# A change to a kernel

A Trainium2 kernel in Tile for eight cores. Each change is traced through the code before it is run; then its result is given, and at the end why.

## The inputs

From the reference program:

~~~python
kernel_name = 'mk_adj_resnorm_d2_adj_r2_957858'
~~~

The reference program's inputs, by name, type and shape, before any split over the cores:

~~~text
x: bfloat16 [16, 512, 512]
adj: bfloat16 [16, 512, 512]
L0_gnn_router_w: bfloat16 [512, 4]
L0_gnn_router_b: bfloat16 [4]
L0_gnn_expert_w: bfloat16 [4, 512, 512]
L0_gnn_bn_gamma: bfloat16 [4, 512]
L0_gnn_bn_beta: bfloat16 [4, 512]
L1_gnn_Wq: bfloat16 [512, 512]
L1_gnn_Wk: bfloat16 [512, 512]
L1_gnn_Wv: bfloat16 [512, 512]
L1_gnn_Wo: bfloat16 [512, 512]
~~~

## The kernel

This version passes the check below.

~~~python
import contextlib
from collections import deque
import numpy as np
import concourse.bass as bass
from concourse import mybir
from concourse.kernels.custom_comms.operand import get_peer_info
from concourse.libnrt import ArmIdentity
F32 = mybir.dt.float32
BF16 = mybir.dt.bfloat16
I32 = mybir.dt.int32
AF = mybir.ActivationFunctionType
ALU = mybir.AluOpType
AX = mybir.AxisListType
PE = mybir.EngineType.PE
POOL = mybir.EngineType.Pool
ACT = mybir.EngineType.Activation
DVE = mybir.EngineType.DVE
SP = mybir.EngineType.SP
NB = 2
N = 512
D = 512
T = 4
NE = 4
NH = 16
HD = 32
BN_EPS = 1e-5
LN_EPS = 1e-5
GROUPS = [list(range(8))]
def input_shard_spec():
    return {
        "x": (("core_a", "core_b", "hbm"), None, None),
        "adj": (("core_a", "core_b", "hbm"), None, None),
    }
def kernel(tc, ins, outs):
    nc = tc.nc
    x, adj, out = ins["x"], ins["adj"], outs[0]
    pid = nc.sync.partition_id()
    ident_np = np.eye(128, dtype=np.float32)
    sel_np = np.zeros((128, 16), np.float32)
    for p in range(128):
        sel_np[p, p % 8] = 1.0
    sel_np[0:8, 8] = 1.0
    sel_np[8:16, 9] = 1.0
    sel_np[:, 10:14] = np.arange(4)[None, :]
    ident_d = nc.inline_tensor(ident_np, "ident_f32")
    sel_d = nc.inline_tensor(sel_np, "sel_f32")
    pa_of = {}
    for k in range(128):
        a = ArmIdentity(k, n=128)
        pa_of[a.logical] = a.pa
    with contextlib.ExitStack() as st:
        cp = st.enter_context(tc.sbuf_pool(name="const", bufs=1))
        wp = st.enter_context(tc.sbuf_pool(name="work", bufs=1))
        pp = st.enter_context(tc.sbuf_pool(name="probs", bufs=2))
        sp = st.enter_context(tc.sbuf_pool(name="small", bufs=2))
        ps = st.enter_context(tc.psum_pool(name="ps", bufs=5))
        po = st.enter_context(tc.psum_pool(name="po", bufs=2))
        pf = st.enter_context(tc.psum_pool(name="pf", bufs=1))
        def bank(dt=F32):
            return ps.tile([128, 512 if dt == F32 else 1024], dt, name="s", tag="s")
        def olbank(dt=F32):
            return po.tile([128, 512 if dt == F32 else 1024], dt, name="ol", tag="ol")
        def fbank():
            return pf.tile([128, 512], F32, name="f", tag="f")
        st.enter_context(tc.manual_schedule(engines={PE, ACT, DVE, SP}))
        nc.scalar.preload_act_table_set("natural_log_exp_and_others")
        xn = [wp.tile([128, T, D], BF16, name=f"xn{b}", tag=f"A{b}") for b in range(NB)]
        an = [wp.tile([128, T, N], BF16, name=f"an{b}", tag=f"B{b}") for b in range(NB)]
        identf = cp.tile([128, 128], F32, name="identf")
        self32 = cp.tile([128, 16], F32, name="self32")
        rwb = cp.tile([128, T, NE], BF16, name="rwb")
        rbb = cp.tile([128, NE], BF16, name="rbb")
        gb = cp.tile([32, 128], BF16, name="gb")
        wraw = {}
        nc.scalar.dma_start(out=identf[:], in_=ident_d[:, :])
        for b in range(NB):
            xv = x[b].rearrange("(t p) d -> p t d", p=128)
            av_ = adj[b].rearrange("(t p) m -> p t m", p=128)
            if b == 0:
                for i in range(2):
                    nc.sync.dma_start(out=xn[b][:, 2 * i : 2 * i + 2, :], in_=xv[:, 2 * i : 2 * i + 2, :])
                for i in range(2):
                    nc.sync.dma_start(out=an[b][:, 2 * i : 2 * i + 2, :], in_=av_[:, 2 * i : 2 * i + 2, :])
            else:
                nc.sync.dma_start(out=xn[b][:], in_=xv)
                nc.sync.dma_start(out=an[b][:], in_=av_)
        nc.scalar.dma_start(out=rwb[:], in_=ins["L0_gnn_router_w"][:, :].rearrange("(t p) e -> p t e", p=128))
        nc.scalar.dma_start(out=rbb[:], in_=ins["L0_gnn_router_b"][:].partition_broadcast(128))
        nc.gpsimd.dma_start(out=self32[:], in_=sel_d[:, :])
        nc.gpsimd.dma_start(out=gb[0:16, :], in_=ins["L0_gnn_bn_gamma"][:, :].rearrange("e (t k) -> (e t) k", k=128))
        nc.gpsimd.dma_start(out=gb[16:32, :], in_=ins["L0_gnn_bn_beta"][:, :].rearrange("e (t k) -> (e t) k", k=128))
        warm = cp.tile([128, 512], BF16, name="warm")
        nc.vector.memset(warm[:], 0.0)
        def warm_pe(n):
            w = olbank()
            for _ in range(n):
                nc.tensor.matmul(w[:], lhsT=warm[:, 0:128], rhs=warm[:], start=True, stop=True)
        warm_pe(9)
        ones_f = cp.tile([128, 128], F32, name="ones_f")
        nc.vector.memset(ones_f[:], 1.0)
        ones32 = cp.tile([128, 32], BF16, name="ones32")
        nc.vector.memset(ones32[:], 1.0)
        eps = cp.tile([128, 1], F32, name="eps")
        nc.vector.memset(eps[:], LN_EPS)
        identb = cp.tile([128, 128], BF16, name="identb")
        nc.vector.tensor_copy(identb[:], identf[:])
        rwf = cp.tile([128, T, NE], F32, name="rwf")
        nc.vector.tensor_copy(rwf[:], rwb[:])
        def rsqrt_eps(dst, src):
            nc.scalar.activation(dst, src, AF.Ln, bias=eps[:])
            nc.scalar.activation(dst, dst, AF.Exp, scale=-0.5)
        xT = [wp.tile([128, T, N], BF16, name=f"xT{b}", tag=f"X{b}") for b in range(NB)]
        aT = [wp.tile([128, T, N], BF16, name=f"aT{b}", tag=f"D{b}") for b in range(NB)]
        eT = [wp.tile([128, T, N], BF16, name=f"eT{b}") for b in range(NB)]
        oT = [wp.tile([128, T, N], F32, name=f"oT{b}", tag=f"Z{b}") for b in range(NB)]
        tT = [wp.tile([128, T, N], BF16, name=f"tT{b}", tag=f"F{b}") for b in range(NB)]
        wsel = [wp.tile([128, T, D], BF16, name=f"wsel{b}", tag=f"C{b}") for b in range(NB)]
        ST = cp.tile([128, NB, T, 2], F32, name="ST")
        xs = cp.tile([128, NB, T], F32, name="xs")
        sc = cp.tile([1, NB, NE], F32, name="sc")
        oh1 = cp.tile([1, NB, NE], F32, name="oh1")
        oh = cp.tile([128, NB, NE], F32, name="oh")
        idx = cp.tile([1, NB], I32, name="idx")
        iota = self32[:, 10:14]
        def transpose4(src, outs_, t_outer):
            order = [(t, h) for t in range(T) for h in range(T)] if t_outer else [(t, h) for h in range(T) for t in range(T)]
            for t, h in order:
                nc.tensor.transpose(
                    outs_[h][:, t * 128 : (t + 1) * 128], src[:, t, h * 128 : (h + 1) * 128], identb[:]
                )
        def x_transpose(b):
            tps = [bank(BF16) for _ in range(T)]
            transpose4(xn[b], tps, b == 0)
            for h in range(T):
                nc.scalar.activation(xT[b][:, h, :], tps[h][:, 0:512], AF.Copy, accum_out=xs[:, b, h : h + 1])
        def adj_transpose(b):
            tps = [bank(BF16), olbank(BF16), olbank(BF16), bank(BF16)]
            transpose4(an[b], tps, b == 0)
            for m in range(T):
                nc.vector.tensor_copy(aT[b][:, m, :], tps[m][:, 0:512])
        def route(b):
            spm = fbank()
            for h in range(T):
                nc.tensor.matmul(
                    spm[0:1, 0:NE], lhsT=xs[:, b, h : h + 1], rhs=rwf[:, h, :], start=h == 0, stop=h == T - 1,
                )
            nc.vector.scalar_tensor_tensor(
                sc[:, b, :], spm[0:1, 0:NE], 1.0 / N, rbb[0:1, :], op0=ALU.mult, op1=ALU.add
            )
            mx = sp.tile([1, 1], F32, name="mx")
            nc.vector.tensor_reduce(mx[:], sc[:, b, :], axis=AX.X, op=ALU.max)
            pen = sp.tile([1, NE], F32, name="pen")
            nc.vector.tensor_scalar(pen[:], sc[:, b, :], mx[:], 4.0, op0=ALU.is_lt, op1=ALU.mult)
            nc.vector.tensor_tensor(pen[:], pen[:], iota[0:1, :], op=ALU.add)
            mi = sp.tile([1, 1], F32, name="mi")
            nc.vector.tensor_reduce(mi[:], pen[:], axis=AX.X, op=ALU.min)
            nc.vector.tensor_scalar_min(mi[:], mi[:], 3.0)
            nc.vector.tensor_copy(idx[:, b : b + 1], mi[:])
            nc.vector.tensor_scalar(oh1[:, b, :], iota[0:1, :], mi[:], None, op0=ALU.is_equal)
            ev = nc.sync.value_load(idx[0:1, b : b + 1], min_val=0, max_val=NE - 1)
            nc.sync.dma_start(
                out=wsel[b][:],
                in_=ins["L0_gnn_expert_w"][bass.ds(ev, 1), :, :].rearrange("e (t p) k -> p (e t) k", p=128),
            )
        def agg(b, extra_dve=None):
            for h in range(T):
                tps = bank()
                for m in range(T):
                    nc.tensor.matmul(
                        tps[:], lhsT=xn[b][:, m, h * 128 : (h + 1) * 128], rhs=aT[b][:, m, :],
                        start=m == 0, stop=m == T - 1,
                    )
                nc.vector.tensor_copy(tT[b][:, h, :], tps[:])
                if extra_dve:
                    extra_dve(h)
        def expert(b, extra_act=None, extra_dve=None):
            for k in range(T):
                ops = bank()
                for h in range(T):
                    nc.tensor.matmul(
                        ops[:], lhsT=wsel[b][:, h, k * 128 : (k + 1) * 128], rhs=tT[b][:, h, :],
                        start=h == 0, stop=h == T - 1,
                    )
                nc.scalar.activation(oT[b][:, k, :], ops[:], AF.Copy)
                bs = sp.tile([128, 6], F32, name="bs")
                nc.vector.bn_stats(bs[:], oT[b][:, k, :])
                nc.vector.bn_aggr(ST[:, b, k, :], bs[:])
                if extra_act:
                    extra_act(k)
                if extra_dve:
                    extra_dve(k)
        rsw = {w: cp.tile([128, T], F32, name=f"rs{w}") for w in ("Wq", "Wk", "Wv")}
        def row_mean(w, t):
            junk = sp.tile([128, D], BF16, name="junk")
            nc.scalar.activation(junk[:], wraw[w][:, t, :], AF.Copy, scale=1.0 / D, accum_out=rsw[w][:, t : t + 1])
        def center(w, t):
            nc.vector.tensor_scalar(wraw[w][:, t, :], wraw[w][:, t, :], rsw[w][:, t : t + 1], None, op0=ALU.subtract)
        def load_w(w):
            wraw[w] = wp.tile([128, T, D], BF16, name=f"raw{w}", tag=f"R{w}")
            nc.sync.dma_start(out=wraw[w][:], in_=ins[f"L1_gnn_{w}"][:, :].rearrange("(t p) h -> p t h", p=128))
        x_transpose(0)
        adj_transpose(0)
        route(0)
        agg(0)
        load_w("Wq")
        x_transpose(1)
        adj_transpose(1)
        route(1)
        for w in ("Wk", "Wv", "Wo"):
            load_w(w)
        ohp = fbank()
        nc.tensor.matmul(
            ohp[:, 0 : NB * NE], lhsT=ones_f[0:1, :], rhs=oh1[:].rearrange("p b e -> p (b e)"), start=True, stop=True
        )
        nc.vector.tensor_copy(oh[:].rearrange("p b e -> p (b e)"), ohp[:, 0 : NB * NE])
        ohs = cp.tile([16, NE], F32, name="ohs")
        nc.vector.tensor_scalar(ohs[:], oh[0:16, 0, :], self32[0:16, 8:9], None, op0=ALU.mult)
        nc.vector.scalar_tensor_tensor(ohs[:], oh[0:16, 1, :], self32[0:16, 9:10], ohs[:], op0=ALU.mult, op1=ALU.add)
        oha = cp.tile([128, NE], F32, name="oha")
        with tc.collective(replica_groups=GROUPS, shared_outs=[oha[:]], sems=1) as cc:
            (recv,) = cc.sems
            inc = cc.remote_dma_broadcast_einops(oha[:], ohs[:], remote_sem=recv, repeat="R p f -> S (R p) f")
            cc.wait_inc(recv, inc, acquire=[oha[:]])
        expert(0, extra_act=lambda k: row_mean("Wq", k))
        for t in range(T):
            row_mean("Wk", t)
        nc.scalar.activation(eT[0][:], aT[0][:], AF.Exp, scale=2.0)
        agg(1, extra_dve=lambda h: center("Wq", h))
        expert(1, extra_act=lambda k: row_mean("Wv", k), extra_dve=lambda k: center("Wk", k))
        sq = cp.tile([128, NB, T], F32, name="sq")
        nc.vector.tensor_tensor(sq[:], ST[:, :, :, 0], ST[:, :, :, 0], op=ALU.mult)
        nc.vector.tensor_tensor(ST[:, :, :, 1], ST[:, :, :, 1], sq[:], op=ALU.add)
        sps = fbank()
        nc.tensor.transpose(sps[0:16, 0:128], ST[:].rearrange("p b t s -> p (b t s)"), identf[:])
        stm = cp.tile([16, 128], F32, name="stm")
        nc.vector.tensor_copy(stm[:], sps[0:16, 0:128])
        sta = cp.tile([128, 128], F32, name="sta")
        with tc.collective(replica_groups=GROUPS, shared_outs=[sta[:]], sems=1) as cc:
            (recv,) = cc.sems
            inc = cc.remote_dma_broadcast_einops(sta[:], stm[:], remote_sem=recv, repeat="R p f -> S (R p) f")
            cc.wait_inc(recv, inc, acquire=[sta[:]])
        wT = {w: wp.tile([128, T, D], BF16, name=f"wT{w}") for w in ("Wq", "Wk", "Wv", "Wo")}
        def transpose_w(w):
            for h in range(T):
                tp = bank(BF16)
                for t in range(T):
                    nc.tensor.transpose(tp[:, t * 128 : (t + 1) * 128], wraw[w][:, t, h * 128 : (h + 1) * 128], identb[:])
                if h % 2:
                    nc.scalar.activation(wT[w][:, h, :], tp[:, 0:512], AF.Copy)
                else:
                    nc.vector.tensor_copy(wT[w][:, h, :], tp[:, 0:512])
        transpose_w("Wk")
        match = cp.tile([128, NB], F32, name="match")
        mtmp = cp.tile([128, NB, NE], F32, name="mtmp")
        nc.vector.tensor_tensor(
            mtmp[:], oh[:], oha[:].unsqueeze(1).to_broadcast([128, NB, NE]), op=ALU.mult
        )
        nc.vector.tensor_reduce(match[:], mtmp[:], axis=AX.X, op=ALU.add)
        cps = olbank()
        nc.tensor.matmul(cps[:, 0:NB], lhsT=ones_f[:], rhs=match[:], start=True, stop=True)
        gps = olbank(BF16)
        nc.tensor.transpose(gps[:, 0:32], gb[:], identb[0:32, 0:32])
        transpose_w("Wq")
        cnt = cp.tile([128, NB], F32, name="cnt")
        rcnt = cp.tile([128, NB], F32, name="rcnt")
        nc.vector.tensor_scalar(cnt[:], cps[:, 0:NB], 0.125, 1.0 / N, op0=ALU.mult, op1=ALU.max)
        nc.vector.reciprocal(rcnt[:], cnt[:])
        nc.vector.tensor_tensor(match[:], match[:], rcnt[:], op=ALU.mult)
        selm = cp.tile([128, NB, 8], F32, name="selm")
        nc.vector.tensor_tensor(
            selm[:], match[:].unsqueeze(2).to_broadcast([128, NB, 8]),
            self32[:, 0:8].unsqueeze(1).to_broadcast([128, NB, 8]), op=ALU.mult,
        )
        gbT = cp.tile([128, 2, NE, T], F32, name="gbT")
        nc.vector.tensor_copy(gbT[:], gps[:, 0:32].rearrange("p (a e t) -> p a e t", a=2, e=NE))
        gsel = cp.tile([128, 2, NB, T], F32, name="gsel")
        for b in range(NB):
            gtmp = sp.tile([128, 2, T, NE], F32, name="gtmp")
            nc.vector.tensor_tensor(
                gtmp[:],
                gbT[:].rearrange("p a e t -> p a t e"),
                oh[:, b, :].unsqueeze(1).unsqueeze(1).to_broadcast([128, 2, T, NE]),
                op=ALU.mult,
            )
            nc.vector.tensor_reduce(gsel[:, :, b, :], gtmp[:], axis=AX.X, op=ALU.add)
        nc.scalar.activation(eT[1][:], aT[1][:], AF.Exp, scale=2.0)
        pst = fbank()
        nc.tensor.matmul(pst[:, 0:16], lhsT=sta[:], rhs=selm[:].rearrange("p b c -> p (b c)"), start=True, stop=True)
        mv = pst[:, 0:16].rearrange("p (b t s) -> p b t s", b=NB, s=2)
        m2 = cp.tile([128, NB, T], F32, name="m2")
        mean = cp.tile([128, NB, T], F32, name="mean")
        nc.vector.tensor_copy(mean[:], mv[:, :, :, 0])
        nc.vector.tensor_tensor(m2[:], mean[:], mean[:], op=ALU.mult)
        nc.vector.tensor_tensor(m2[:], mv[:, :, :, 1], m2[:], op=ALU.subtract)
        av = cp.tile([128, NB, T], F32, name="av")
        bv = cp.tile([128, NB, T], F32, name="bv")
        rsqrt_eps(av[:], m2[:])
        nc.vector.tensor_tensor(av[:], av[:], gsel[:, 0], op=ALU.mult)
        nc.vector.tensor_tensor(bv[:], mean[:], av[:], op=ALU.mult)
        nc.vector.tensor_tensor(bv[:], gsel[:, 1], bv[:], op=ALU.subtract)
        for t in range(T):
            center("Wv", t)
        transpose_w("Wv")
        transpose_w("Wo")
        G = [[wp.tile([128, 7, 2, D], BF16, name=f"G{b}{h}") for h in range(2)] for b in range(NB)]
        ob = [wp.tile([128, T, D], BF16, name=f"ob{b}", tag=["RWv", "RWo"][b]) for b in range(NB)]
        oTn = [wp.tile([128, T, N], BF16, name=f"oTn{b}", tag=["RWq", "RWk"][b]) for b in range(NB)]
        zT = [wp.tile([128, T, N], BF16, name=f"zT{b}", tag=f"F{b}") for b in range(NB)]
        zs = [wp.tile([128, T, N], BF16, name=f"zs{b}", tag=f"C{b}") for b in range(NB)]
        qT = [wp.tile([128, T, N], BF16, name=f"qT{b}", tag=f"A{b}") for b in range(NB)]
        kT = [wp.tile([128, T, N], BF16, name=f"kT{b}", tag=f"B{b}") for b in range(NB)]
        V = [wp.tile([128, T, D], BF16, name=f"V{b}", tag=f"D{b}") for b in range(NB)]
        rstd = [cp.tile([128, T], F32, name=f"rstd{b}") for b in range(NB)]
        rbc = [wp.tile([128, N], F32, name=f"rbc{b}") for b in range(NB)]
        zq = {}
        ys = {}
        def y_tile(b, k):
            y = ys[b, k] = sp.tile([128, N], BF16, name="y", bufs=4)
            nc.scalar.activation(y[:], oT[b][:, k, :], AF.Relu, scale=av[:, b, k : k + 1], bias=bv[:, b, k : k + 1])
        def z_tile(b, k, eng):
            if k == 0:
                zq[b] = wp.tile([128, T, N], BF16, name=f"zq{b}", tag="zq")
            nc.vector.tensor_tensor(zT[b][:, k, :], ys.pop((b, k))[:], xT[b][:, k, :], op=ALU.add)
            eng.tensor_tensor(zq[b][:, k, :], zT[b][:, k, :], zT[b][:, k, :], op=ALU.mult)
        def stats_mm(b, f, ks=range(T)):
            for k in ks:
                for t in range(T):
                    for i, src in enumerate((zT[b], zq[b])):
                        nc.tensor.matmul(
                            f[:, 2 * t + i : 2 * t + i + 1], lhsT=src[:, k, t * 128 : (t + 1) * 128],
                            rhs=ones32[:, 0:1], start=k == 0 and t == 0 and i == 0,
                            stop=k == T - 1 and t == T - 1 and i == 1,
                        )
        mzs, vzs = {}, {}
        def stats_dve(b, f):
            mz = mzs[b] = cp.tile([128, T, 2], F32, name=f"mz{b}")
            nc.vector.tensor_scalar(mz[:].rearrange("p t i -> p (t i)"), f[:, 0 : 2 * T], 1.0 / D, None, op0=ALU.mult)
            vz = vzs[b] = cp.tile([128, T], F32, name=f"vz{b}")
            nc.vector.tensor_tensor(vz[:], mz[:, :, 0], mz[:, :, 0], op=ALU.mult)
            nc.vector.tensor_tensor(vz[:], mz[:, :, 1], vz[:], op=ALU.subtract)
        def stats_act(b):
            rsqrt_eps(rstd[b][:], vzs[b][:])
        def bcast_mm(b, f):
            for t in range(T):
                nc.tensor.matmul(
                    f[:, t * 128 : (t + 1) * 128], lhsT=rstd[b][:, t : t + 1].to_broadcast([128, 128]), rhs=identf[:],
                    start=True, stop=True,
                )
        def bcast_post(b, f):
            nc.vector.tensor_copy(rbc[b][:], f[:])
        def zscale(b):
            for k in range(T):
                nc.gpsimd.tensor_tensor(zs[b][:, k, :], zT[b][:, k, :], rbc[b][:], op=ALU.mult)
        def qk_mm(b, d, w, f):
            for h in range(T):
                nc.tensor.matmul(
                    f[:], lhsT=wT[w][:, h, d * 128 : (d + 1) * 128], rhs=zT[b][:, h, :], start=h == 0, stop=h == T - 1
                )
        def qk_post(b, d, w, f):
            dst = qT if w == "Wq" else kT
            nc.vector.tensor_tensor(dst[b][:, d, :], f[:], rbc[b][:], op=ALU.mult)
        def v_mm(b, t, f):
            for h in range(T):
                nc.tensor.matmul(
                    f[:], lhsT=zT[b][:, h, t * 128 : (t + 1) * 128], rhs=wT["Wv"][:, h, :], start=h == 0, stop=h == T - 1
                )
        def v_post(b, t, f):
            nc.vector.tensor_scalar(V[b][:, t, :], f[:], rstd[b][:, t : t + 1], None, op0=ALU.mult)
        def wo_mm(b, t, f, ds=range(T), first=True, last=True):
            for d in ds:
                nc.tensor.matmul(
                    f[:], lhsT=oTn[b][:, d, t * 128 : (t + 1) * 128], rhs=wT["Wo"][:, d, :],
                    start=first and d == ds[0], stop=False if not last else d == ds[-1],
                )
        def res_mm(b, t, f):
            for k in range(T):
                nc.tensor.matmul(
                    f[:, k * 128 : (k + 1) * 128], lhsT=zs[b][:, k, t * 128 : (t + 1) * 128], rhs=identb[:],
                    start=k == 0, stop=False,
                )
        lnv = {}
        def ln_copy(b, t, f):
            z2 = lnv[b, t] = sp.tile([128, D], F32, name="z2"), sp.tile([128, 3], F32, name="mvt")
            nc.vector.tensor_copy(z2[0][:], f[:])
        def ln_stats(b, t, src=None):
            z2, mvt = lnv[b, t]
            bs = sp.tile([128, 6], F32, name="lbs")
            nc.vector.bn_stats(bs[:], z2[:])
            nc.vector.bn_aggr(mvt[:, 0:2], bs[:])
        def ln_act(b, t):
            mvt = lnv[b, t][1]
            rsqrt_eps(mvt[:, 2:3], mvt[:, 1:2])
        def ln_out(b, t):
            z2, mvt = lnv.pop((b, t))
            nc.vector.tensor_scalar(
                ob[b][:, t, :], z2[:], mvt[:, 0:1], mvt[:, 2:3], op0=ALU.subtract, op1=ALU.mult
            )
        outv = out[:, :, :].rearrange("(r b) (t p) c -> b p r t c", b=NB, p=128)
        def send(b, half, cc):
            recv = cc.sems[2 * b + half]
            g = G[b][half]
            t0 = 2 * half
            for arm in tc.SwitchCoreId([POOL], n=128):
                r = arm.logical % 8
                base = arm.logical - r
                root = pa_of[base]
                if r == 0:
                    total = 0
                    for s in range(1, 8):
                        total += get_peer_info(pa_of[base + s], root).peer_dma_mask.bit_count()
                    cc.wait_entry_barrier(synchronizes=[g[:]])
                    cc.wait_inc(recv, total, acquire=[g[:]])
                else:
                    info = get_peer_info(arm.pa, root)
                    cc.remote_dma(
                        g[:, r - 1].rearrange("p t c -> p (t c)"),
                        ob[b][:, t0 : t0 + 2, :].rearrange("p t c -> p (t c)"),
                        remote_sem=recv, pid=info.peer_pid, routing_id=info.peer_routing_id,
                        dma_engine_mask=info.peer_dma_mask,
                    )
            nc.sync.dma_start(out=outv[b, :, 0, t0 : t0 + 2], in_=ob[b][:, t0 : t0 + 2, :], cond=pid == 0)
            for r in range(1, 8):
                nc.sync.dma_start(out=outv[b, :, r, t0 : t0 + 2], in_=g[:, r - 1], cond=pid == 0)
        units = deque()
        early, dve_jobs, act_jobs = {}, {}, {}
        def unit(mm, dve):
            units.append((mm, dve))
        def run_pe(g):
            if units:
                mm, dve = units.popleft()
                f = fbank()
                mm(f)
                early.setdefault(g + 1, []).append(lambda: dve(f, g + 1))
        def run(jobs, g):
            for fn in jobs.pop(g, []):
                fn()
        def qk_unit(b, d, w):
            unit(lambda f: qk_mm(b, d, w, f), lambda f, g: qk_post(b, d, w, f))
        def v_unit(b, t):
            unit(lambda f: v_mm(b, t, f), lambda f, g: v_post(b, t, f))
        def wo_unit(b, t, cc):
            def mm(f):
                res_mm(b, t, f)
                wo_mm(b, t, f, first=False)
            def post(f, g):
                ln_copy(b, t, f)
                dve_jobs.setdefault(g, []).append(lambda: ln_stats(b, t))
                act_jobs.setdefault(g + 1, []).append(lambda: ln_act(b, t))
                def finish():
                    ln_out(b, t)
                    if t % 2:
                        send(b, t // 2, cc)
                dve_jobs.setdefault(g + 1, []).append(finish)
            unit(mm, post)
        groups = [(b, half, q, mp) for b in range(NB) for half in range(2) for q in range(T) for mp in range(2)]
        p2s, ols = {}, {}
        def scores(g):
            b, half, q, mp = groups[g]
            n0 = half * 256
            tiles = [bank() for _ in range(4)]
            for mi in range(2):
                m = 2 * mp + mi
                for j in range(4):
                    nc.tensor.matmul(
                        tiles[j][:, mi * 256 : mi * 256 + 256],
                        lhsT=kT[b][32 * j : 32 * j + 32, q, m * 128 : (m + 1) * 128],
                        rhs=qT[b][32 * j : 32 * j + 32, q, n0 : n0 + 256],
                        start=True, stop=True,
                    )
            p = pp.tile([128, 4, 2, 256], BF16, name="p", bufs=2)
            p2 = pp.tile([128, 4, 2, 256], BF16, name="p2", bufs=3)
            run(early, g)
            for j in range(4):
                nc.scalar.activation(
                    p[:, j], tiles[j][:].rearrange("p (a n) -> p a n", a=2), AF.Exp, scale=float(D) ** -0.5
                )
                if j % 2:
                    nc.vector.tensor_tensor(
                        p2[:, j - 1 : j + 1], p[:, j - 1 : j + 1],
                        eT[b][:, 2 * mp : 2 * mp + 2, n0 : n0 + 256].unsqueeze(1).to_broadcast([128, 2, 2, 256]),
                        op=ALU.mult,
                    )
            p2s[g] = p2
        def pv(g):
            b, half, q, mp = groups[g]
            if mp == 0:
                ols[g] = olbank()
            ol = ols[g - mp]
            p2 = p2s.pop(g)
            for mi in range(2):
                m = 2 * mp + mi
                for j in range(4):
                    h = 4 * q + j
                    nc.tensor.matmul(
                        ol[32 * j : 32 * j + 32, 0:256], lhsT=V[b][:, m, h * 32 : h * 32 + 32], rhs=p2[:, j, mi, :],
                        start=m == 0, stop=False,
                    )
                for j in range(4):
                    nc.tensor.matmul(
                        ol[32 * j : 32 * j + 32, 256:512], lhsT=ones32[:], rhs=p2[:, j, mi, :],
                        start=False, stop=m == T - 1,
                    )
        def normalize(g):
            b, half, q, mp = groups[g]
            if mp == 1:
                ol = ols.pop(g - 1)
                lr = sp.tile([128, 256], F32, name="lr")
                nc.scalar.activation(lr[:], ol[:, 256:512], AF.Ln)
                nc.scalar.activation(lr[:], lr[:], AF.Exp, scale=-1.0)
                nc.vector.tensor_tensor(
                    oTn[b][:, q, half * 256 : half * 256 + 256], ol[:, 0:256], lr[:], op=ALU.mult
                )
        with tc.collective(
            replica_groups=GROUPS, shared_outs=[G[b][h][:] for b in range(NB) for h in range(2)], sems=4,
            alternate_barrier_sems=True,
        ) as cc:
            fk, fq, fk1, f = olbank(), olbank(), bank(), fbank()
            for k in range(T):
                y_tile(0, k)
                z_tile(0, k, nc.vector)
                for w, d, dst in (("Wk", 0, fk), ("Wq", 0, fq), ("Wk", 1, fk1)):
                    nc.tensor.matmul(
                        dst[:], lhsT=wT[w][:, k, d * 128 : d * 128 + 128], rhs=zT[0][:, k, :], start=k == 0, stop=k == T - 1
                    )
                stats_mm(0, f, [k])
            y_tile(1, 0)
            y_tile(1, 1)
            stats_dve(0, f)
            stats_act(0)
            fv0 = bank()
            v_mm(0, 0, fv0)
            fb = bank()
            bcast_mm(0, fb)
            nc.scalar.activation(rbc[0][:], fb[:], AF.Copy)
            fv1 = fbank()
            v_mm(0, 1, fv1)
            qk_post(0, 0, "Wk", fk)
            qk_post(0, 0, "Wq", fq)
            qk_post(0, 1, "Wk", fk1)
            for t, fv in ((0, fv0), (1, fv1)):
                nc.scalar.activation(V[0][:, t, :], fv[:], AF.Copy, scale=rstd[0][:, t : t + 1])
            late_v = {}
            def v_late():
                for t in (2, 3):
                    late_v[t] = olbank()
                    v_mm(0, t, late_v[t])
                early.setdefault(1, []).extend([lambda t=t: v_post(0, t, late_v[t]) for t in (2, 3)])
            qk_unit(0, 1, "Wq")
            for d in (2, 3):
                qk_unit(0, d, "Wk")
                qk_unit(0, d, "Wq")
            def stats_post(f, g):
                stats_dve(1, f)
                act_jobs.setdefault(g, []).append(lambda: stats_act(1))
            unit(lambda f: stats_mm(1, f), stats_post)
            v_unit(1, 0)
            unit(lambda f: bcast_mm(1, f), lambda f, g: bcast_post(1, f))
            v_unit(1, 1)
            v_unit(1, 2)
            wo_unit(0, 0, cc)
            wo_unit(0, 1, cc)
            for d in (0, 1):
                qk_unit(1, d, "Wk")
                qk_unit(1, d, "Wq")
            v_unit(1, 3)
            for d in (2, 3):
                qk_unit(1, d, "Wk")
                qk_unit(1, d, "Wq")
            wo_unit(0, 2, cc)
            wo_unit(0, 3, cc)
            last = len(groups) - 1
            dve_jobs[0] = [lambda: z_tile(1, 0, nc.gpsimd)]
            dve_jobs[1] = [lambda: z_tile(1, 1, nc.gpsimd), lambda: y_tile(1, 2)]
            dve_jobs[2] = [lambda: z_tile(1, 2, nc.gpsimd), lambda: y_tile(1, 3)]
            dve_jobs[3] = [lambda: z_tile(1, 3, nc.gpsimd)]
            dve_jobs.setdefault(4, []).append(lambda: zscale(0))
            dve_jobs.setdefault(15, []).append(lambda: zscale(1))
            for g in range(last + 1):
                if g == 26:
                    wo_unit(1, 0, cc)
                    wo_unit(1, 1, cc)
                scores(g)
                run(act_jobs, g)
                if g == 0:
                    v_late()
                if g >= 2:
                    pv(g - 2)
                run_pe(g)
                run(dve_jobs, g)
                if g >= 2:
                    normalize(g - 2)
            pv(last - 1)
            assert not units and not early
            tails = {}
            for t in (2, 3):
                tails[t] = bank()
                res_mm(1, t, tails[t])
                wo_mm(1, t, tails[t], ds=range(0, 3), first=False, last=False)
            pv(last)
            normalize(last)
            for t in (2, 3):
                wo_mm(1, t, tails[t], ds=range(3, 4), first=False)
                lnv[1, t] = tails[t], sp.tile([128, 3], F32, name="mvt")
                ln_stats(1, t)
            for t in (2, 3):
                ln_act(1, t)
            for t in (2, 3):
                ln_out(1, t)
            send(1, 1, cc)
~~~

## The check

Each version is built for the chip and then run in the instruction-level simulator with its race detector on. The run must end, and the outputs must be finite and agree with the reference within bounds. A version can fail by a data race, a semaphore race, a deadlock, NaN or inf, wrong values, a read of memory that it has not written, or a refusal by the build. The simulator fills memory that was never written with NaN and refuses most reads of bytes that still belong to an earlier tile. Tile gives a tile its slot at its first write; tiles of one tag take their slots in the order in which the code first writes them, while other ready work may be reordered; a deadlock over slots is found when the kernel is built.

## Change 1, to the kernel above

~~~diff
--- before.py
+++ after.py
@@ -72,6 +72,9 @@
         rbb = cp.tile([128, NE], BF16, name="rbb")
         gb = cp.tile([32, 128], BF16, name="gb")
         wraw = {}
+        def load_w(w):
+            wraw[w] = wp.tile([128, T, D], BF16, name=f"raw{w}", tag=f"R{w}")
+            nc.sync.dma_start(out=wraw[w][:], in_=ins[f"L1_gnn_{w}"][:, :].rearrange("(t p) h -> p t h", p=128))
         nc.scalar.dma_start(out=identf[:], in_=ident_d[:, :])
         for b in range(NB):
             xv = x[b].rearrange("(t p) d -> p t d", p=128)
@@ -84,6 +87,8 @@
             else:
                 nc.sync.dma_start(out=xn[b][:], in_=xv)
                 nc.sync.dma_start(out=an[b][:], in_=av_)
+        for w in ("Wq", "Wk"):
+            load_w(w)
         nc.scalar.dma_start(out=rwb[:], in_=ins["L0_gnn_router_w"][:, :].rearrange("(t p) e -> p t e", p=128))
         nc.scalar.dma_start(out=rbb[:], in_=ins["L0_gnn_router_b"][:].partition_broadcast(128))
         nc.gpsimd.dma_start(out=self32[:], in_=sel_d[:, :])
@@ -183,7 +188,7 @@
                     )
                 nc.scalar.activation(oT[b][:, k, :], ops[:], AF.Copy)
                 bs = sp.tile([128, 6], F32, name="bs")
-                nc.vector.bn_stats(bs[:], oT[b][:, k, :])
+                nc.vector.bn_stats(bs[:], ops[:])
                 nc.vector.bn_aggr(ST[:, b, k, :], bs[:])
                 if extra_act:
                     extra_act(k)
@@ -195,18 +200,16 @@
             nc.scalar.activation(junk[:], wraw[w][:, t, :], AF.Copy, scale=1.0 / D, accum_out=rsw[w][:, t : t + 1])
         def center(w, t):
             nc.vector.tensor_scalar(wraw[w][:, t, :], wraw[w][:, t, :], rsw[w][:, t : t + 1], None, op0=ALU.subtract)
-        def load_w(w):
-            wraw[w] = wp.tile([128, T, D], BF16, name=f"raw{w}", tag=f"R{w}")
-            nc.sync.dma_start(out=wraw[w][:], in_=ins[f"L1_gnn_{w}"][:, :].rearrange("(t p) h -> p t h", p=128))
         x_transpose(0)
         adj_transpose(0)
         route(0)
+        for t in range(T):
+            row_mean("Wq", t)
         agg(0)
-        load_w("Wq")
         x_transpose(1)
         adj_transpose(1)
         route(1)
-        for w in ("Wk", "Wv", "Wo"):
+        for w in ("Wv", "Wo"):
             load_w(w)
         ohp = fbank()
         nc.tensor.matmul(
@@ -221,12 +224,35 @@
             (recv,) = cc.sems
             inc = cc.remote_dma_broadcast_einops(oha[:], ohs[:], remote_sem=recv, repeat="R p f -> S (R p) f")
             cc.wait_inc(recv, inc, acquire=[oha[:]])
-        expert(0, extra_act=lambda k: row_mean("Wq", k))
+        expert(0, extra_act=lambda k: row_mean("Wk", k))
         for t in range(T):
-            row_mean("Wk", t)
-        nc.scalar.activation(eT[0][:], aT[0][:], AF.Exp, scale=2.0)
+            row_mean("Wv", t)
+        nc.scalar.activation(eT[0][:, 0:2], aT[0][:, 0:2], AF.Exp, scale=2.0)
         agg(1, extra_dve=lambda h: center("Wq", h))
-        expert(1, extra_act=lambda k: row_mean("Wv", k), extra_dve=lambda k: center("Wk", k))
+        match = cp.tile([128, NB], F32, name="match")
+        mtmp = cp.tile([128, NB, NE], F32, name="mtmp")
+        nc.vector.tensor_tensor(
+            mtmp[:], oh[:], oha[:].unsqueeze(1).to_broadcast([128, NB, NE]), op=ALU.mult
+        )
+        nc.vector.tensor_reduce(match[:], mtmp[:], axis=AX.X, op=ALU.add)
+        expert(1, extra_dve=lambda k: center("Wk", k) if k < 3 else None)
+        wT = {w: wp.tile([128, T, D], BF16, name=f"wT{w}") for w in ("Wq", "Wk", "Wv", "Wo")}
+        def transpose_w(w, act=(1, 3), tiles=range(T)):
+            for h in tiles:
+                tp = bank(BF16)
+                for t in range(T):
+                    nc.tensor.transpose(tp[:, t * 128 : (t + 1) * 128], wraw[w][:, t, h * 128 : (h + 1) * 128], identb[:])
+                if h in act:
+                    nc.scalar.activation(wT[w][:, h, :], tp[:, 0:512], AF.Copy)
+                else:
+                    nc.vector.tensor_copy(wT[w][:, h, :], tp[:, 0:512])
+        transpose_w("Wo", act=range(T))
+        cps = olbank()
+        nc.tensor.matmul(cps[:, 0:NB], lhsT=ones_f[:], rhs=match[:], start=True, stop=True)
+        gps = olbank(BF16)
+        nc.tensor.transpose(gps[:, 0:32], gb[:], identb[0:32, 0:32])
+        transpose_w("Wq", act=(0, 1), tiles=range(2))
+        nc.scalar.activation(eT[0][:, 2:4], aT[0][:, 2:4], AF.Exp, scale=2.0)
         sq = cp.tile([128, NB, T], F32, name="sq")
         nc.vector.tensor_tensor(sq[:], ST[:, :, :, 0], ST[:, :, :, 0], op=ALU.mult)
         nc.vector.tensor_tensor(ST[:, :, :, 1], ST[:, :, :, 1], sq[:], op=ALU.add)
@@ -239,28 +265,6 @@
             (recv,) = cc.sems
             inc = cc.remote_dma_broadcast_einops(sta[:], stm[:], remote_sem=recv, repeat="R p f -> S (R p) f")
             cc.wait_inc(recv, inc, acquire=[sta[:]])
-        wT = {w: wp.tile([128, T, D], BF16, name=f"wT{w}") for w in ("Wq", "Wk", "Wv", "Wo")}
-        def transpose_w(w):
-            for h in range(T):
-                tp = bank(BF16)
-                for t in range(T):
-                    nc.tensor.transpose(tp[:, t * 128 : (t + 1) * 128], wraw[w][:, t, h * 128 : (h + 1) * 128], identb[:])
-                if h % 2:
-                    nc.scalar.activation(wT[w][:, h, :], tp[:, 0:512], AF.Copy)
-                else:
-                    nc.vector.tensor_copy(wT[w][:, h, :], tp[:, 0:512])
-        transpose_w("Wk")
-        match = cp.tile([128, NB], F32, name="match")
-        mtmp = cp.tile([128, NB, NE], F32, name="mtmp")
-        nc.vector.tensor_tensor(
-            mtmp[:], oh[:], oha[:].unsqueeze(1).to_broadcast([128, NB, NE]), op=ALU.mult
-        )
-        nc.vector.tensor_reduce(match[:], mtmp[:], axis=AX.X, op=ALU.add)
-        cps = olbank()
-        nc.tensor.matmul(cps[:, 0:NB], lhsT=ones_f[:], rhs=match[:], start=True, stop=True)
-        gps = olbank(BF16)
-        nc.tensor.transpose(gps[:, 0:32], gb[:], identb[0:32, 0:32])
-        transpose_w("Wq")
         cnt = cp.tile([128, NB], F32, name="cnt")
         rcnt = cp.tile([128, NB], F32, name="rcnt")
         nc.vector.tensor_scalar(cnt[:], cps[:, 0:NB], 0.125, 1.0 / N, op0=ALU.mult, op1=ALU.max)
@@ -283,7 +287,13 @@
                 op=ALU.mult,
             )
             nc.vector.tensor_reduce(gsel[:, :, b, :], gtmp[:], axis=AX.X, op=ALU.add)
-        nc.scalar.activation(eT[1][:], aT[1][:], AF.Exp, scale=2.0)
+        center("Wk", 3)
+        for t in range(T):
+            center("Wv", t)
+        transpose_w("Wq", tiles=(2, 3))
+        transpose_w("Wk")
+        transpose_w("Wv")
+        warm_pe(2)
         pst = fbank()
         nc.tensor.matmul(pst[:, 0:16], lhsT=sta[:], rhs=selm[:].rearrange("p b c -> p (b c)"), start=True, stop=True)
         mv = pst[:, 0:16].rearrange("p (b t s) -> p b t s", b=NB, s=2)
@@ -298,11 +308,9 @@
         nc.vector.tensor_tensor(av[:], av[:], gsel[:, 0], op=ALU.mult)
         nc.vector.tensor_tensor(bv[:], mean[:], av[:], op=ALU.mult)
         nc.vector.tensor_tensor(bv[:], gsel[:, 1], bv[:], op=ALU.subtract)
-        for t in range(T):
-            center("Wv", t)
-        transpose_w("Wv")
-        transpose_w("Wo")
-        G = [[wp.tile([128, 7, 2, D], BF16, name=f"G{b}{h}") for h in range(2)] for b in range(NB)]
+        warm_pe(7)
+        chunks = [(0, 0, 2), (0, 2, 2), (1, 0, 2), (1, 2, 1), (1, 3, 1)]
+        G = [wp.tile([128, 7, nt, D], BF16, name=f"G{i}") for i, (_, _, nt) in enumerate(chunks)]
         ob = [wp.tile([128, T, D], BF16, name=f"ob{b}", tag=["RWv", "RWo"][b]) for b in range(NB)]
         oTn = [wp.tile([128, T, N], BF16, name=f"oTn{b}", tag=["RWq", "RWk"][b]) for b in range(NB)]
         zT = [wp.tile([128, T, N], BF16, name=f"zT{b}", tag=f"F{b}") for b in range(NB)]
@@ -342,9 +350,8 @@
             rsqrt_eps(rstd[b][:], vzs[b][:])
         def bcast_mm(b, f):
             for t in range(T):
-                nc.tensor.matmul(
-                    f[:, t * 128 : (t + 1) * 128], lhsT=rstd[b][:, t : t + 1].to_broadcast([128, 128]), rhs=identf[:],
-                    start=True, stop=True,
+                nc.tensor.transpose(
+                    f[:, t * 128 : (t + 1) * 128], rstd[b][:, t : t + 1].to_broadcast([128, 128]), identf[:]
                 )
         def bcast_post(b, f):
             nc.vector.tensor_copy(rbc[b][:], f[:])
@@ -396,10 +403,10 @@
                 ob[b][:, t, :], z2[:], mvt[:, 0:1], mvt[:, 2:3], op0=ALU.subtract, op1=ALU.mult
             )
         outv = out[:, :, :].rearrange("(r b) (t p) c -> b p r t c", b=NB, p=128)
-        def send(b, half, cc):
-            recv = cc.sems[2 * b + half]
-            g = G[b][half]
-            t0 = 2 * half
+        def send(i, cc):
+            recv = cc.sems[i]
+            g = G[i]
+            b, t0, nt = chunks[i]
             for arm in tc.SwitchCoreId([POOL], n=128):
                 r = arm.logical % 8
                 base = arm.logical - r
@@ -414,13 +421,13 @@
                     info = get_peer_info(arm.pa, root)
                     cc.remote_dma(
                         g[:, r - 1].rearrange("p t c -> p (t c)"),
-                        ob[b][:, t0 : t0 + 2, :].rearrange("p t c -> p (t c)"),
+                        ob[b][:, t0 : t0 + nt, :].rearrange("p t c -> p (t c)"),
                         remote_sem=recv, pid=info.peer_pid, routing_id=info.peer_routing_id,
                         dma_engine_mask=info.peer_dma_mask,
                     )
-            nc.sync.dma_start(out=outv[b, :, 0, t0 : t0 + 2], in_=ob[b][:, t0 : t0 + 2, :], cond=pid == 0)
+            nc.sync.dma_start(out=outv[b, :, 0, t0 : t0 + nt], in_=ob[b][:, t0 : t0 + nt, :], cond=pid == 0)
             for r in range(1, 8):
-                nc.sync.dma_start(out=outv[b, :, r, t0 : t0 + 2], in_=g[:, r - 1], cond=pid == 0)
+                nc.sync.dma_start(out=outv[b, :, r, t0 : t0 + nt], in_=g[:, r - 1], cond=pid == 0)
         units = deque()
         early, dve_jobs, act_jobs = {}, {}, {}
         def unit(mm, dve):
@@ -430,7 +437,7 @@
                 mm, dve = units.popleft()
                 f = fbank()
                 mm(f)
-                early.setdefault(g + 1, []).append(lambda: dve(f, g + 1))
+                early.setdefault(g, []).append(lambda: dve(f, g))
         def run(jobs, g):
             for fn in jobs.pop(g, []):
                 fn()
@@ -448,103 +455,110 @@
                 act_jobs.setdefault(g + 1, []).append(lambda: ln_act(b, t))
                 def finish():
                     ln_out(b, t)
-                    if t % 2:
-                        send(b, t // 2, cc)
+                    for i, (cb, t0, nt) in enumerate(chunks):
+                        if (cb, t0 + nt - 1) == (b, t):
+                            send(i, cc)
                 dve_jobs.setdefault(g + 1, []).append(finish)
             unit(mm, post)
-        groups = [(b, half, q, mp) for b in range(NB) for half in range(2) for q in range(T) for mp in range(2)]
+        groups = []
+        for b, n0, nw in ((0, 0, 256), (0, 256, 256), (1, 0, 256), (1, 256, 128), (1, 384, 128)):
+            for q in range(T):
+                for m0 in range(0, T, 512 // nw):
+                    groups.append((b, n0, nw, q, range(m0, m0 + 512 // nw)))
         p2s, ols = {}, {}
         def scores(g):
-            b, half, q, mp = groups[g]
-            n0 = half * 256
+            b, n0, nw, q, ms = groups[g]
             tiles = [bank() for _ in range(4)]
-            for mi in range(2):
-                m = 2 * mp + mi
+            for i, m in enumerate(ms):
                 for j in range(4):
                     nc.tensor.matmul(
-                        tiles[j][:, mi * 256 : mi * 256 + 256],
+                        tiles[j][:, i * nw : (i + 1) * nw],
                         lhsT=kT[b][32 * j : 32 * j + 32, q, m * 128 : (m + 1) * 128],
-                        rhs=qT[b][32 * j : 32 * j + 32, q, n0 : n0 + 256],
+                        rhs=qT[b][32 * j : 32 * j + 32, q, n0 : n0 + nw],
                         start=True, stop=True,
                     )
-            p = pp.tile([128, 4, 2, 256], BF16, name="p", bufs=2)
-            p2 = pp.tile([128, 4, 2, 256], BF16, name="p2", bufs=3)
-            run(early, g)
+            return tiles
+        def probs(g, tiles):
+            b, n0, nw, q, ms = groups[g]
+            nm = len(ms)
+            p = pp.tile([128, 4, nm, nw], BF16, name="p", bufs=2)
+            p2 = pp.tile([128, 4, nm, nw], BF16, name="p2", bufs=3)
             for j in range(4):
                 nc.scalar.activation(
-                    p[:, j], tiles[j][:].rearrange("p (a n) -> p a n", a=2), AF.Exp, scale=float(D) ** -0.5
+                    p[:, j], tiles[j][:].rearrange("p (a n) -> p a n", a=nm), AF.Exp, scale=float(D) ** -0.5
                 )
                 if j % 2:
-                    nc.vector.tensor_tensor(
-                        p2[:, j - 1 : j + 1], p[:, j - 1 : j + 1],
-                        eT[b][:, 2 * mp : 2 * mp + 2, n0 : n0 + 256].unsqueeze(1).to_broadcast([128, 2, 2, 256]),
-                        op=ALU.mult,
-                    )
+                    for i in range(0, nm, 2):
+                        nc.vector.tensor_tensor(
+                            p2[:, j - 1 : j + 1, i : i + 2], p[:, j - 1 : j + 1, i : i + 2],
+                            eT[b][:, ms[0] + i : ms[0] + i + 2, n0 : n0 + nw].unsqueeze(1).to_broadcast([128, 2, 2, nw]),
+                            op=ALU.mult,
+                        )
+                if j == 1:
+                    run(early, g)
             p2s[g] = p2
         def pv(g):
-            b, half, q, mp = groups[g]
-            if mp == 0:
-                ols[g] = olbank()
-            ol = ols[g - mp]
+            b, n0, nw, q, ms = groups[g]
+            if ms[0] == 0:
+                ols[b, n0, q] = olbank()
+            ol = ols[b, n0, q]
             p2 = p2s.pop(g)
-            for mi in range(2):
-                m = 2 * mp + mi
+            for i, m in enumerate(ms):
                 for j in range(4):
                     h = 4 * q + j
                     nc.tensor.matmul(
-                        ol[32 * j : 32 * j + 32, 0:256], lhsT=V[b][:, m, h * 32 : h * 32 + 32], rhs=p2[:, j, mi, :],
+                        ol[32 * j : 32 * j + 32, 0:nw], lhsT=V[b][:, m, h * 32 : h * 32 + 32], rhs=p2[:, j, i, :],
                         start=m == 0, stop=False,
                     )
                 for j in range(4):
                     nc.tensor.matmul(
-                        ol[32 * j : 32 * j + 32, 256:512], lhsT=ones32[:], rhs=p2[:, j, mi, :],
+                        ol[32 * j : 32 * j + 32, nw : 2 * nw], lhsT=ones32[:], rhs=p2[:, j, i, :],
                         start=False, stop=m == T - 1,
                     )
         def normalize(g):
-            b, half, q, mp = groups[g]
-            if mp == 1:
-                ol = ols.pop(g - 1)
-                lr = sp.tile([128, 256], F32, name="lr")
-                nc.scalar.activation(lr[:], ol[:, 256:512], AF.Ln)
+            b, n0, nw, q, ms = groups[g]
+            if ms[-1] == T - 1:
+                ol = ols.pop((b, n0, q))
+                lr = sp.tile([128, nw], F32, name="lr")
+                nc.scalar.activation(lr[:], ol[:, nw : 2 * nw], AF.Ln)
                 nc.scalar.activation(lr[:], lr[:], AF.Exp, scale=-1.0)
-                nc.vector.tensor_tensor(
-                    oTn[b][:, q, half * 256 : half * 256 + 256], ol[:, 0:256], lr[:], op=ALU.mult
-                )
+                nc.vector.tensor_tensor(oTn[b][:, q, n0 : n0 + nw], ol[:, 0:nw], lr[:], op=ALU.mult)
         with tc.collective(
-            replica_groups=GROUPS, shared_outs=[G[b][h][:] for b in range(NB) for h in range(2)], sems=4,
+            replica_groups=GROUPS, shared_outs=[g[:] for g in G], sems=len(G),
             alternate_barrier_sems=True,
         ) as cc:
-            fk, fq, fk1, f = olbank(), olbank(), bank(), fbank()
             for k in range(T):
                 y_tile(0, k)
+            y_tile(1, 0)
+            fk, fq, f = olbank(), olbank(), fbank()
+            for k in range(T):
                 z_tile(0, k, nc.vector)
-                for w, d, dst in (("Wk", 0, fk), ("Wq", 0, fq), ("Wk", 1, fk1)):
-                    nc.tensor.matmul(
-                        dst[:], lhsT=wT[w][:, k, d * 128 : d * 128 + 128], rhs=zT[0][:, k, :], start=k == 0, stop=k == T - 1
-                    )
+                for w, dst in (("Wk", fk), ("Wq", fq)):
+                    nc.tensor.matmul(dst[:], lhsT=wT[w][:, k, 0:128], rhs=zT[0][:, k, :], start=k == 0, stop=k == T - 1)
                 stats_mm(0, f, [k])
-            y_tile(1, 0)
-            y_tile(1, 1)
+            nc.scalar.activation(eT[1][:, 0:2], aT[1][:, 0:2], AF.Exp, scale=2.0)
             stats_dve(0, f)
             stats_act(0)
-            fv0 = bank()
-            v_mm(0, 0, fv0)
+            fk1 = bank()
+            qk_mm(0, 1, "Wk", fk1)
             fb = bank()
             bcast_mm(0, fb)
             nc.scalar.activation(rbc[0][:], fb[:], AF.Copy)
-            fv1 = fbank()
-            v_mm(0, 1, fv1)
+            fv0, fv1 = bank(), fbank()
+            v_mm(0, 0, fv0)
             qk_post(0, 0, "Wk", fk)
             qk_post(0, 0, "Wq", fq)
             qk_post(0, 1, "Wk", fk1)
-            for t, fv in ((0, fv0), (1, fv1)):
-                nc.scalar.activation(V[0][:, t, :], fv[:], AF.Copy, scale=rstd[0][:, t : t + 1])
+            y_tile(1, 1)
+            nc.scalar.activation(V[0][:, 0, :], fv0[:], AF.Copy, scale=rstd[0][:, 0:1])
+            s0 = scores(0)
+            v_mm(0, 1, fv1)
+            early.setdefault(0, []).append(lambda: v_post(0, 1, fv1))
             late_v = {}
-            def v_late():
-                for t in (2, 3):
-                    late_v[t] = olbank()
-                    v_mm(0, t, late_v[t])
-                early.setdefault(1, []).extend([lambda t=t: v_post(0, t, late_v[t]) for t in (2, 3)])
+            for t in (2, 3):
+                late_v[t] = olbank()
+                v_mm(0, t, late_v[t])
+                early.setdefault(t - 2, []).append(lambda t=t: v_post(0, t, late_v[t]))
             qk_unit(0, 1, "Wq")
             for d in (2, 3):
                 qk_unit(0, d, "Wk")
@@ -553,10 +567,9 @@
                 stats_dve(1, f)
                 act_jobs.setdefault(g, []).append(lambda: stats_act(1))
             unit(lambda f: stats_mm(1, f), stats_post)
-            v_unit(1, 0)
             unit(lambda f: bcast_mm(1, f), lambda f, g: bcast_post(1, f))
-            v_unit(1, 1)
-            v_unit(1, 2)
+            for t in range(T - 1):
+                v_unit(1, t)
             wo_unit(0, 0, cc)
             wo_unit(0, 1, cc)
             for d in (0, 1):
@@ -569,41 +582,41 @@
             wo_unit(0, 2, cc)
             wo_unit(0, 3, cc)
             last = len(groups) - 1
-            dve_jobs[0] = [lambda: z_tile(1, 0, nc.gpsimd)]
-            dve_jobs[1] = [lambda: z_tile(1, 1, nc.gpsimd), lambda: y_tile(1, 2)]
-            dve_jobs[2] = [lambda: z_tile(1, 2, nc.gpsimd), lambda: y_tile(1, 3)]
+            dve_jobs[0] = [lambda: z_tile(1, 0, nc.gpsimd), lambda: y_tile(1, 2)]
+            dve_jobs[1] = [lambda: z_tile(1, 1, nc.gpsimd), lambda: y_tile(1, 3)]
+            dve_jobs[2] = [lambda: z_tile(1, 2, nc.gpsimd)]
             dve_jobs[3] = [lambda: z_tile(1, 3, nc.gpsimd)]
+            act_jobs[12] = [lambda: nc.scalar.activation(eT[1][:, 2:4], aT[1][:, 2:4], AF.Exp, scale=2.0)]
             dve_jobs.setdefault(4, []).append(lambda: zscale(0))
             dve_jobs.setdefault(15, []).append(lambda: zscale(1))
             for g in range(last + 1):
                 if g == 26:
                     wo_unit(1, 0, cc)
                     wo_unit(1, 1, cc)
-                scores(g)
-                run(act_jobs, g)
-                if g == 0:
-                    v_late()
+                if g == 30:
+                    wo_unit(1, 2, cc)
+                tiles = scores(g) if g else s0
                 if g >= 2:
                     pv(g - 2)
                 run_pe(g)
+                probs(g, tiles)
+                run(act_jobs, g)
                 run(dve_jobs, g)
                 if g >= 2:
                     normalize(g - 2)
             pv(last - 1)
-            assert not units and not early
-            tails = {}
-            for t in (2, 3):
-                tails[t] = bank()
-                res_mm(1, t, tails[t])
-                wo_mm(1, t, tails[t], ds=range(0, 3), first=False, last=False)
+            normalize(last - 1)
+            run(act_jobs, last + 1)
+            run(dve_jobs, last + 1)
+            assert not units and not early and not act_jobs and not dve_jobs
+            tail = bank()
+            res_mm(1, 3, tail)
+            wo_mm(1, 3, tail, ds=range(0, 3), first=False, last=False)
             pv(last)
             normalize(last)
-            for t in (2, 3):
-                wo_mm(1, t, tails[t], ds=range(3, 4), first=False)
-                lnv[1, t] = tails[t], sp.tile([128, 3], F32, name="mvt")
-                ln_stats(1, t)
-            for t in (2, 3):
-                ln_act(1, t)
-            for t in (2, 3):
-                ln_out(1, t)
-            send(1, 1, cc)
+            wo_mm(1, 3, tail, ds=range(3, 4), first=False)
+            lnv[1, 3] = tail, sp.tile([128, 3], F32, name="mvt")
+            ln_stats(1, 3)
+            ln_act(1, 3)
+            ln_out(1, 3)
+            send(4, cc)
~~~

### Trace

1. The hunks in order.
 - `load_w` moves up, and Wq and Wk load before routing (tags `RWq`, `RWk`, SP queue).
 - `bn_stats` reads `ops` (PSUM, tag `s`) instead of `oT`.
 - `row_mean` of Wq, Wk and Wv each move one phase earlier; only Wv and Wo load after `route(1)`.
 - The `eT[0]` exp splits into 0:2 and 2:4; `match`, `wT`, `transpose_w`, `cps` and `gps` move; `center("Wk", 3)` is separate.
 - The whole-tile `eT[1]` exp before `pst` is removed; `warm_pe(2)` and `warm_pe(7)` are added (tag `ol`).
 - `G` becomes five tiles by `chunks`; `send(i, cc)` uses five semaphores.
 - `bcast_mm` uses a transpose.
 - `run_pe` files its post under `early[g]`; `scores` and `probs` split; groups become width 256 or 128.
 - The prologue is rewritten: `eT[1][:, 0:2]` there, and `eT[1][:, 2:4]` in `act_jobs[12]`.
 - `act_jobs`, `dve_jobs` and the tail are reworked for one last t.

2. Early loads and means. `row_mean("Wq", t)` follows `route(0)`, and `wraw["Wq"]` is filled by a DMA issued before it. `row_mean("Wv", t)` after `expert(0)` reads a tile whose load is issued after `route(1)`, earlier in the code. Every raw tile has its own tag, so no slot is taken from another. `center("Wq", h)` in `agg(1)` comes after its means; `center("Wk", 3)` and `center("Wv", t)` come before the transposes of Wk and Wv. Wo was never centred. Closed.

3. `nc.vector.bn_stats(bs[:], ops[:])`: is a PSUM source legal? VectorE reads PSUM in any dtype at an element-aligned address, and there is one PSUM input of 512 fp32, one bank. ScalarE reads the same bank; the Trainium skill's PSUM page makes two engines on one bank and quadrant a collision, so order matters. Tile tracks dependencies by bank and serialises the pair. Closed.

4. `bcast_mm`: `nc.tensor.transpose(f[...], rstd.to_broadcast([128, 128]), identf)`. out[i, j] = in[j, i] = rstd[j], the same as the former matmul. Input and output are both fp32. Values agree.

5. Warm tiles on tag `ol`, two slots. `cps` is read by `cnt` and `gps` by `gbT`, both before `warm_pe(2)` in code. `warm_pe(2)`, `warm_pe(7)`, `fk` and `fq` then rotate with nothing outstanding. Closed.

6. Tag `y`, `bufs=4`. `y_tile(0, 0..3)` and `y_tile(1, 0)` make five writes on ACT before any `z_tile`. The fifth waits for `z_tile(0, 0)` on DVE, which needs `y(0, 0)` and `xT[0]`. DVE does not wait on the fifth. Closed. The sixth, `y_tile(1, 1)`, needs `z_tile(0, 1)`, earlier on DVE. Closed.

7. Prologue banks, tag `s`, five slots: `fk1`, `fb`, `fv0`, then four for `scores(0)`, seven in all. The third and fourth score tiles need two of the slots of `fk1`, `fb` and `fv0` back, read by `qk_post(0, 1, "Wk", fk1)`, the `rbc[0]` copy and the `V[0][:, 0, :]` activation, all before. `fv1` is the sole `f` slot, and `run_pe(0)` needs it back; its reader `v_post(0, 1, fv1)` is in `early[0]`, run in `probs(0)` on DVE. That needs p of j 0 and 1 from ACT, which come from scores already issued. PE waits, then goes on. Closed.

8. Units and their trips. The queue before the loop: index 0 `qk_unit(0, 1, "Wq")`; 1 to 4 the d = 2, 3 pairs; 5 `stats_mm(1)`; 6 `bcast_mm(1)`; 7, 8, 9 `v_unit(1, 0..2)`; 10, 11 `wo_unit(0, 0)`, `wo_unit(0, 1)`. `run_pe(g)` pops one per g, so index equals g, and its post runs in `probs(g)` through `early[g]`. At g = 5 `stats_post` adds `stats_act(1)` to `act_jobs[5]`, run after `probs(5)`; at g = 6 `bcast_mm(1)` reads `rstd[1]`. In order.

9. The moved `eT[1]` read. `aT = [wp.tile(... tag=f"D{b}")...]` and `V = [wp.tile(... tag=f"D{b}")...]`, in pool `wp` with `bufs=1`. `aT[1]` and `V[1]` therefore share one slot, `D1`. Before the change the last reader of `aT[1]` was the whole-tile exp, ahead of everything in the loop. Now `act_jobs[12]` holds `nc.scalar.activation(eT[1][:, 2:4], aT[1][:, 2:4], ...)`. Is the first write of `V[1]` after that?

10. By step 8, `v_unit(1, 0)` is index 7: at g = 7 `v_mm` runs on PE and `v_post(1, 0)` writes `V[1][:, 0, :]` on DVE in `probs(7)`, after j = 1. That is five trips before `run(act_jobs, 12)`. The slot `D1` is released only when all accessors of `aT[1]` are done, and the exp of trip 12 is one. So DVE's write at g = 7 waits on ACT's trip 12.

11. Can ACT reach trip 12 without that DVE write? PE, ACT, DVE and SP are all under `manual_schedule`, so each keeps the code's order. Behind the blocked `v_post` on DVE sits the j = 3 multiply of trip 7, which reads p of trip 7. Tag `p` has `bufs=2`: the p of trip 9 takes the slot of trip 7's p, which is not released until that multiply is done. ACT therefore stops at trip 9's first exp, at the latest. Trip 12's exp stands behind it. The cycle: `V[1]` write (DVE, 7) waits for the exp (ACT, 12), which waits for p of trip 9 (ACT), which waits for the multiply (DVE, 7), behind the `V[1]` write. No timing breaks it.

12. Could another setting move either end? `act_jobs[12] = [...]` is assigned once and only appended to by `setdefault`; the unit order is fixed by the printed calls. `eT[1][:, 0:2]` in the prologue is early enough. The same question for `aT[0]` and `V[0]` closes: `eT[0][:, 2:4]` is computed before `sps`, long before `V[0]`.

13. The rest. `G` has 2+2+2+1+1 = 8 t-units times 7 rows, the same bytes as four halves of 2. `chunks` end at (0,1), (0,3), (1,1), (1,2), (1,3), so `send` fires once each, the last by `send(4, cc)`; `sems=len(G)` is 5. Groups: 8 + 8 + 8 + 4 + 4 = 32, last = 31. For nw = 128, nm = 4 and the p tile keeps 1024 × 2 bytes. `wo_unit(1, 2)` at g = 30 pops by 31 or before, its finish at 32 covered by `run(dve_jobs, last + 1)`. No earlier fault appears.

14. Weighing. The only fault found is the slot cycle on `D1`, certain on every schedule that keeps the engines' code order, and found when the kernel is built, ahead of any simulated run. A report as a stale read would need `V[1]` to take the slot while a reader of `aT[1]` is pending, but release depends on all accessors. The forecast is a deadlock.

Verdict before the run: it deadlocks (chance of passing: 4 in 100).

### Result

The version deadlocked.

~~~text
concourse.bass_interp.DeadlockException: Deadlock detected!
Tile V1_689 (needed by I-1170, InstTensorScalarPtr from kernel.py::375) is waiting for a slot of tag 'D1' of pool 'work' (bufs=1); all of that tag's slots are held by aT1_170.
Tile f_1207 (needed by I-1208, InstMatmult from kernel.py::371) is waiting for a slot of tag 'f' (without tag= or offset=, a tile's tag is its name) of pool 'pf' (bufs=1); all of that tag's slots are held by f_1160.
If the tiles on a line above must be live at the same time, raise bufs= for their tag or give some of them another tag.
Core 0, ins I-1173, InstTensorTensor from kernel.py::492 deadlocked waiting for instruction I-1170, InstTensorScalarPtr from kernel.py::375 to start in instruction I-1173
Core 0, ins I-1177, InstTensorTensor from kernel.py::525 deadlocked waiting for instruction I-1173, InstTensorTensor from kernel.py::492 to start in instruction I-1177
Core 0, ins I-1209, InstMatmult from kernel.py::371 deadlocked waiting for instruction I-1208, InstMatmult from kernel.py::371 to start in instruction I-1209
Core 0, ins I-1210, InstMatmult from kernel.py::371 deadlocked waiting for instruction I-1209, InstMatmult from kernel.py::371 to start in instruction I-1210
Core 0, ins I-1216, InstTensorTensor from kernel.py::492 deadlocked waiting for instruction I-1177, InstTensorTensor from kernel.py::525 to start in instruction I-1216
Core 0, ins I-1217, InstTensorScalarPtr from kernel.py::375 deadlocked waiting for instruction I-1211, InstMatmult from kernel.py::371 to complete in instruction I-1217
Core 0, ins I-1217, InstTensorScalarPtr from kernel.py::375 deadlocked waiting for instruction I-1216, InstTensorTensor from kernel.py::492 to start in instruction I-1217
Core 0, ins I-1220, InstTensorTensor from kernel.py::492 deadlocked waiting for instruction I-1217, InstTensorScalarPtr from kernel.py::375 to start in instruction I-1220
Core 0, ins I-1225, InstMatmult from kernel.py::474 deadlo
~~~

## Trying a fix

Steps 9 to 11 found this: V1_689, needed by I-1170, is V[1] at trip 7, and aT1_170 is aT[1], holding D1 for act_jobs[12]. The wait of f_1207 on f_1160 follows from it. The late exp must precede trip 7, so trip 4 serves.

~~~diff
--- before.py
+++ after.py
@@ -587,5 +587,5 @@
             dve_jobs[2] = [lambda: z_tile(1, 2, nc.gpsimd)]
             dve_jobs[3] = [lambda: z_tile(1, 3, nc.gpsimd)]
-            act_jobs[12] = [lambda: nc.scalar.activation(eT[1][:, 2:4], aT[1][:, 2:4], AF.Exp, scale=2.0)]
+            act_jobs[4] = [lambda: nc.scalar.activation(eT[1][:, 2:4], aT[1][:, 2:4], AF.Exp, scale=2.0)]
             dve_jobs.setdefault(4, []).append(lambda: zscale(0))
             dve_jobs.setdefault(15, []).append(lambda: zscale(1))
~~~

At trip 4 the exp needs only aT[1], complete before the loop, so D1 is free before v_post(1, 0) at trip 7. eT[1] is first multiplied at trip 16. No tile or byte is added, and act_jobs[5] still takes stats_act(1). The unit trips, the y, s, ol and f slots and the five sends recount cleanly. A fault hidden in the collectives or in the broadcast transpose remains the main risk. Chance of passing: 88 in 100.

The patched version passed the check.

The pass confirms that `act_jobs[4]` frees `D1` in time and that no second fault stood behind it for the check; the patched version was not run on a chip. It cures the fault and keeps the exp in the loop, deferred by fewer trips. "The late exp must precede trip 7" is too strong: by recount, ScalarE could still reach it at trips 7 or 8. No other place needs mending.

## Why change 1 failed

With one slot per tag, the next tile's first write waits for every access of the old tile, those later in the code included. Engines with fixed order must therefore reach the last access without passing anything queued behind that write. The rule comes from the tags, `bufs=1` and the checker's message. Before the change, the whole-tile `eT[1]` exp ahead of the loop protected these lines. The patch cures the fault for the check.

On a chip. The build stops while the instructions are being ordered, so no program exists and nothing reaches a chip.

The trace in hindsight. Steps 9 to 11 decided it, and the message confirms their first link. Step 7 holds on recount: with five slots the first two score tiles take the free ones, and the third and fourth reuse two of those of `fk1`, `fb` and `fv0`. Step 13 is false in two numbers. A `p` tile holds 2048 elements of 2 bytes per partition, not 1024, for both widths (4 × 2 × 256 and 4 × 4 × 128). `wo_unit(1, 2)` finds the queue empty and is popped at g = 30, so its finish is filed under 31, inside the loop, not under 32. Neither number bears on the verdict. Step 3's doubt about VectorE and ScalarE on one bank is settled for the check by the patched version, which keeps those lines and passes.

To carry over. When a late read of a tile is deferred into a pipelined loop, find the next tile of the same tag and compare the trip of its first write with the trip of that read; with one slot and fixed engine order, a write that comes first can deadlock.
